# A change to a kernel

A Trainium2 kernel in Tile for eight cores. Each change is traced through the code before it is run; then its result is given, and at the end why.

## The inputs

From the reference program:

~~~python
kernel_name = 'mk_adaln_d1_jaxref_r8_0d9c51'
~~~

The reference program's inputs, by name, type and shape, before any split over the cores:

~~~text
L0_attn_x: bfloat16 [2, 1024, 256]
L0_attn_Wq: bfloat16 [256, 256]
L0_attn_bq: bfloat16 [256]
L0_attn_Wk: bfloat16 [256, 256]
L0_attn_bk: bfloat16 [256]
L0_attn_Wv: bfloat16 [256, 256]
L0_attn_bv: bfloat16 [256]
L0_attn_Wo: bfloat16 [256, 256]
L0_attn_bo: bfloat16 [256]
L0_ffn_gate_w: bfloat16 [32, 256]
L0_ffn_w1: bfloat16 [32, 256, 176]
L0_ffn_w2: bfloat16 [32, 176, 256]
L0_ffn_w3: bfloat16 [32, 256, 176]
L0_ffn_sw1: bfloat16 [256, 352]
L0_ffn_sw2: bfloat16 [352, 256]
L0_ffn_sw3: bfloat16 [256, 352]
L0_c: bfloat16 [2, 256]
L0_wmod: bfloat16 [256, 1536]
~~~

## The kernel

This version passes the check below.

~~~python
import numpy as np
import concourse.bass as bass
import concourse.tile as tile
from concourse import mybir
import ml_dtypes
BF = mybir.dt.bfloat16
F32 = mybir.dt.float32
ACTF = mybir.ActivationFunctionType
ALU = mybir.AluOpType
AX = mybir.AxisListType
GROUPS = [list(range(8))]
NE = 32
NI = 176
CAP = 256.0
TINY = float(np.finfo(np.float32).tiny)
def input_shard_spec():
    ax = ("core_a", "core_b", "hbm")
    return {
        "L0_attn_x": (None, ax, None),
        "L0_attn_Wq": (None, ax),
        "L0_attn_Wk": (None, ax),
        "L0_attn_Wv": (None, ax),
        "L0_attn_bq": (ax,),
        "L0_attn_bk": (ax,),
        "L0_ffn_w1": (ax, None, None),
        "L0_ffn_w3": (ax, None, None),
    }
def _tables():
    bf = ml_dtypes.bfloat16
    ratio = np.float32(2.0 ** (-8.0 / 16))
    slopes = (ratio ** np.arange(1, 17, dtype=np.float32)).astype(np.float32)
    dist = np.arange(1 - 1024, 1, dtype=np.float32)
    auxr = np.zeros((8, 7, 1024), np.float32)
    for g in range(8):
        auxr[g, 0] = 1.0
        for h in range(2):
            v = (np.float32(4.0) * slopes[2 * g + h] * dist).astype(np.float32)
            hi = v.astype(bf).astype(np.float32)
            r = v - hi
            mid = r.astype(bf).astype(np.float32)
            lo = r - mid
            auxr[g, 1 + 3 * h] = hi
            auxr[g, 2 + 3 * h] = mid
            auxr[g, 3 + 3 * h] = lo
    auxl = np.zeros((7, 128), np.float32)
    for h in range(2):
        q0, k0 = 32 * h, 64 + 32 * h
        auxl[0, q0 + 16:q0 + 19] = 1.0
        auxl[0, k0 + 19:k0 + 22] = 1.0
        auxl[1 + 3 * h, q0 + 19] = -1.0
        for i in range(3):
            auxl[1 + 3 * h + i, k0 + 16 + i] = 1.0
    cw = np.zeros((8, 2, 16), np.float32)
    for p in range(8):
        cw[p, 0, 0:8] = np.arange(8) < p
        cw[p, 1, 0:8] = 1.0
        cw[p, 1, 8:16] = np.arange(8) < p
    ident = np.eye(128, dtype=np.float32)
    neg = -30000.0
    mkk = np.tril(np.full((128, 128), neg, np.float32), -1)
    tri = np.triu(np.ones((128, 128), np.float32), 1)
    ones = np.ones((128, 128), np.float32)
    sel = np.zeros((128, 128), np.float32)
    for h in range(2):
        sel[32 * h:32 * h + 16, h] = 1.0
        sel[64 + 32 * h:64 + 32 * h + 16, 2 + h] = 1.0
    mats = np.stack([ident, mkk, ones, tri, sel, mkk.T], axis=1)
    cw = np.ascontiguousarray(np.broadcast_to(cw[:, None], (8, 128, 2, 16)))
    return auxr.astype(bf), auxl.astype(bf), cw, mats.astype(bf)
def kernel(tc, ins, outs):
    nc = tc.nc
    x = ins["L0_attn_x"]
    out = outs[0]
    auxr_np, auxl_np, cw_np, mats_np = _tables()
    auxr_d = nc.inline_tensor(auxr_np, name="auxrtab")
    auxl_d = nc.inline_tensor(auxl_np, name="auxltab")
    cw_d = nc.inline_tensor(cw_np, name="cwtab")
    negi_d = nc.inline_tensor(np.ascontiguousarray(np.broadcast_to(-np.arange(1, 33, dtype=np.float32), (128, 32))), name="negitab")
    mats_d = nc.inline_tensor(mats_np, name="matstab")
    from contextlib import ExitStack
    with ExitStack() as st:
        sb = st.enter_context(tc.sbuf_pool(name="sb", bufs=1))
        wk = st.enter_context(tc.sbuf_pool(name="wk", bufs=2))
        ps = st.enter_context(tc.psum_pool(name="ps", bufs=1))
        BANK = 2048
        def scores_tile(name):
            return ps.tile([128, 1024], F32, name=name, tag="S", bufs=2, offset=0)
        def hidden_tile(name):
            return ps.tile([128, 1024], F32, name=name, tag="hh", bufs=3, offset=0)
        def bank(name, tag, k, bufs=1, dt=F32):
            return ps.tile([128, 512 if dt == F32 else 1024], dt, name=name, tag=tag, bufs=bufs, offset=k * BANK)
        def coll(dst, src, **kw):
            with tc.collective(replica_groups=GROUPS, shared_outs=[dst], sems=1) as cc:
                (r,) = cc.sems
                inc = cc.remote_dma_broadcast_einops(dst, src, remote_sem=r, **kw)
                cc.wait_inc(r, inc, acquire=[dst])
        wz = sb.tile([128, 512], BF, name="wz")
        nc.vector.memset(wz[:], 0.0)
        xo = sb.tile([128, 2, 256], BF, name="xo")
        nc.sync.dma_start(out=xo[:], in_=x.rearrange("b p d -> p b d"))
        c2 = sb.tile([2, 256], BF, name="c2")
        nc.scalar.dma_start(out=c2[:], in_=ins["L0_c"][:, :])
        mats = sb.tile([128, 6, 128], BF, name="mats")
        nc.scalar.dma_start(out=mats[:], in_=mats_d[:, :, :])
        ident, mkk, ones, tri, sel, mkq = [mats[:, i, :] for i in range(6)]
        wmod = sb.tile([128, 2, 1536], BF, name="wmod")
        wmsrc = ins["L0_wmod"].rearrange("(j p) m -> p j m", p=128)
        nc.scalar.dma_start(out=wmod[:, :, 0:512], in_=wmsrc[:, :, 0:512])
        auxl = sb.tile([128, 128], BF, name="auxl")
        nc.vector.memset(auxl[:], 0.0)
        nc.scalar.dma_start(out=auxl[0:7, :], in_=auxl_d[:, :])
        brow = sb.tile([1, 2, 32], BF, name="brow")
        wqkv = sb.tile([128, 3, 2, 32], BF, name="wqkv")
        for i, n in enumerate(["Wq", "Wk", "Wv"]):
            nc.sync.dma_start(out=wqkv[:, i], in_=ins["L0_attn_" + n].rearrange("(j p) m -> p j m", p=128))
        for i, n in enumerate(["bq", "bk"]):
            nc.sync.dma_start(out=brow[:, i, :], in_=ins["L0_attn_" + n].rearrange("(o m) -> o m", o=1))
        w13m = sb.tile([128, 2, 4, 2, NI], BF, name="w13m")
        for wi, n in enumerate(["w1", "w3"]):
            nc.sync.dma_start(out=w13m[:, wi], in_=ins["L0_ffn_" + n].rearrange("e (p j) i -> p e j i", j=2))
        pid = nc.sync.partition_id()
        auxr = sb.tile([128, 1024], BF, name="auxr")
        nc.vector.memset(auxr[:], 0.0)
        nc.sync.dma_start(out=auxr[0:7, :], in_=auxr_d[bass.ds(pid, 1), :, :].rearrange("g p t -> p (g t)"))
        wo = sb.tile([128, 2, 256], BF, name="wo")
        bvc = sb.tile([128, 2], BF, name="bvc")
        bor = sb.tile([1, 256], BF, name="bor")
        gw = sb.tile([32, 256], BF, name="gw")
        cwt = sb.tile([128, 2, 16], F32, name="cwt")
        negi = sb.tile([128, 32], F32, name="negi")
        def load_small(_):
            return [
                nc.sync.dma_start(out=wmod[:, :, 512:1536], in_=wmsrc[:, :, 512:1536]),
                nc.sync.dma_start(out=wo[:], in_=ins["L0_attn_Wo"].rearrange("(j p) m -> p j m", p=128)),
                nc.sync.dma_start(out=bvc[:], in_=ins["L0_attn_bv"].rearrange("(j p) -> p j", p=128)),
                nc.sync.dma_start(out=bor[:], in_=ins["L0_attn_bo"].rearrange("(o m) -> o m", o=1)),
                nc.sync.dma_start(out=gw[:], in_=ins["L0_ffn_gate_w"][:, :]),
                nc.sync.dma_start(out=cwt[:], in_=cw_d[bass.ds(pid, 1), :, :, :].rearrange("g p a k -> p (g a) k")),
                nc.sync.dma_start(out=negi[:], in_=negi_d[:, :]),
            ]
        w13 = [sb.tile([128, 4, 8, 352], BF, name="w13q%d" % q) for q in range(2)]
        w13o = [sb.tile([128, 4, 352], BF, name="w13o%d" % q) for q in range(2)]
        w2s = sb.tile([128, 47, 256], BF, name="w2s")
        sw13 = sb.tile([128, 2, 2, 352], BF, name="sw13")
        w2flat = ins["L0_ffn_w2"].rearrange("e i d -> (e i) d").rearrange("(p c) d -> p c d", c=44)
        def load_shared(_):
            return [nc.sync.dma_start(out=sw13[:, wi], in_=ins["L0_ffn_" + n].rearrange("(p j) i -> p j i", j=2))
                    for wi, n in enumerate(["sw1", "sw3"])] + [
                nc.sync.dma_start(out=w2s[:, 44:46, :], in_=ins["L0_ffn_sw2"][0:256, :].rearrange("(c p) d -> p c d", p=128)),
                nc.sync.dma_start(out=w2s[0:96, 46, :], in_=ins["L0_ffn_sw2"][256:352, :])]
        def load_w2(q):
            return [nc.sync.dma_start(out=w2s[:, 22 * q:22 * q + 22, :], in_=w2flat[:, 22 * q:22 * q + 22, :])]
        def own_w13(q, wi, copy):
            for j in range(2):
                copy(out=w13o[q][:, 2 * wi + j, :].rearrange("p (e k c) -> p e k c", e=4, k=4),
                     in_=w13m[:, wi, :, j, :].rearrange("p e (k c) -> p e k c", k=4)[:, :, :, 22 * q:22 * q + 22])
        def send_w13(q, wi, n=1):
            coll(w13[q][:, 2 * wi:2 * wi + 2 * n], w13o[q][:, 2 * wi:2 * wi + 2 * n], repeat="R p a f -> S p a R f")
        mrk = sb.tile([1, 8], BF, name="mrk")
        def gated(slot, src, loads):
            m = nc.gpsimd.tensor_copy(out=mrk[:, slot:slot + 1], in_=src)
            for fn, i in loads:
                for d in fn(i):
                    tc.add_manual_dep(d.ins, m.ins.name, mybir.DependencyInfo(mybir.DependencyClass.Sync, mybir.DependencyReason.DATA), reason="weights behind the exchange")
        done = {}
        heap = []
        def start(t, gen):
            heap.append([t, len(heap), gen])
        def run():
            waiting = []
            now = 0.0
            while heap or waiting:
                assert heap, [w[0] for w in waiting]
                heap.sort(key=lambda e: (e[0], e[1]))
                t, i, gen = heap.pop(0)
                now = max(now, t)
                try:
                    r = next(gen)
                except StopIteration:
                    r = None
                if isinstance(r, str):
                    if r in done:
                        heap.append([now, i, gen])
                    else:
                        waiting.append((r, i, gen))
                elif r is not None:
                    heap.append([now + r, i, gen])
                for w in [w for w in waiting if w[0] in done]:
                    waiting.remove(w)
                    heap.append([now, w[1], w[2]])
        def half(name, dt=F32, late=False):
            t = bank(name, "ml", 7) if late else bank(name, "m", 5, 3)
            return t[:] if dt == F32 else t[:].bitcast(dt)
        st.enter_context(tc.manual_schedule())
        junk = sb.tile([1, 8], F32, name="junk")
        nc.vector.memset(junk[:], 0.0)
        nc.scalar.activation(junk[:], junk[:], ACTF.Tanh)
        mhalf = sb.tile([128, 8], F32, name="mhalf")
        nc.vector.memset(mhalf[:], -0.5)
        wqp = sb.tile([128, 2, 128], BF, name="wqp")
        nc.vector.memset(wqp[:], 0.0)
        vau, kz = [], []
        for b in range(2):
            v = sb.tile([128, 8, 2, 17], BF, name="vau%d" % b)
            nc.vector.memset(v[:], 1.0)
            vau.append(v)
            kz.append(sb.tile([128, 2, 1024], BF, name="kz%d" % b))
        nc.gpsimd.memset(kz[0][:], 0.0)
        th = sb.tile([2, 256], F32, name="th")
        nc.scalar.activation(th[:], c2[:], ACTF.Tanh, scale=0.5)
        sc = sb.tile([2, 256], BF, name="sc")
        def rstd(dst, var):
            nc.vector.tensor_scalar_add(out=dst, in0=var, scalar1=1e-5)
            nc.gpsimd.tensor_tensor(out=dst, in0=dst, in1=mhalf[:, 0:dst.shape[1]], op=ALU.pow)
        def warm(n):
            pw = half("pw")
            for i in range(n):
                nc.tensor.matmul(pw, lhsT=wz[:, 0:128], rhs=wz[:], start=True, stop=True)
        stt = sb.tile([128, 2, 6], F32, name="stt")
        mv = sb.tile([128, 2, 2], F32, name="mv")
        rs = sb.tile([128, 2], F32, name="rs")
        for b in range(2):
            nc.vector.bn_stats(out=stt[:, b, :], in_=xo[:, b, :])
        for b in range(2):
            nc.vector.bn_aggr(out=mv[:, b, :], in_=stt[:, b, :])
        rstd(rs[:], mv[:, :, 1])
        nc.gpsimd.memset(kz[1][:], 0.0)
        nc.vector.scalar_tensor_tensor(out=th[:], in0=th[:], scalar=1.0, in1=c2[:], op0=ALU.add, op1=ALU.mult)
        nc.vector.tensor_scalar_mul(out=sc[:], in0=th[:], scalar1=0.5)
        xn = sb.tile([128, 2, 256], BF, name="xn")
        for b in range(2):
            nc.vector.tensor_scalar(out=xn[:, b, :], in0=xo[:, b, :], scalar1=mv[:, b, 0:1], scalar2=rs[:, b:b + 1], op0=ALU.subtract, op1=ALU.mult)
        warm(11)
        ptp = half("ptp", BF)
        for j in range(2):
            nc.tensor.transpose(ptp[:, 4 * j:4 * j + 2], sc[:, j * 128:(j + 1) * 128], ident[0:2, 0:2])
        scT = sb.tile([128, 2, 2], BF, name="scT")
        nc.vector.tensor_copy(out=scT[:], in_=ptp[:, 0:8].rearrange("p (j k) -> p j k", j=2)[:, :, 0:2])
        pm1 = half("pm1")
        for k in range(4):
            for j in range(2):
                nc.tensor.matmul(pm1[:, 2 * k:2 * k + 2], lhsT=wmod[:, j, k * 128:(k + 1) * 128], rhs=scT[:, j, :], start=j == 0, stop=j == 1)
        sac = sb.tile([128, 2, 2], F32, name="sac")
        cac = sb.tile([128, 2, 2], F32, name="cac")
        pm1v = pm1[:, 0:8].rearrange("p (k j r) -> p k j r", k=2, j=2)
        nc.vector.tensor_copy(out=sac[:], in_=pm1v[:, 0])
        nc.vector.tensor_scalar_add(out=cac[:], in0=pm1v[:, 1], scalar1=1.0)
        hTall = []
        for b in range(2):
            pt = half("pt", BF)
            hTo = sb.tile([128, 2, 128], BF, name="hTo%d" % b)
            for j in range(2):
                nc.tensor.transpose(pt[:, j * 128:(j + 1) * 128], xn[:, b, j * 128:(j + 1) * 128], ident)
            for j in range(2):
                if (j + b) % 2 == 0:
                    nc.vector.tensor_scalar(out=hTo[:, j, :], in0=pt[:, j * 128:(j + 1) * 128], scalar1=cac[:, j, b:b + 1], scalar2=sac[:, j, b:b + 1], op0=ALU.mult, op1=ALU.add)
                else:
                    nc.scalar.activation(hTo[:, j, :], pt[:, j * 128:(j + 1) * 128], ACTF.Identity, scale=cac[:, j, b:b + 1], bias=sac[:, j, b:b + 1])
            ha = sb.tile([128, 8, 256], BF, name="hTall%d" % b)
            hTall.append((ha, hTo))
        def gather_h(b):
            ha, hTo = hTall[b]
            coll(ha[:], hTo[:].rearrange("p j t -> p (j t)"), repeat="R p f -> S p R f")
        gather_h(0)
        gated(3, hTall[1][1][0:1, 0, 0:1], [(load_small, 0)])
        gather_h(1)
        warm(10)
        for i in range(2):
            nc.vector.tensor_copy(
                out=wqp[:, :, 64 * i:64 * i + 64].rearrange("p j (h r) -> p j h r", h=2)[:, :, :, 0:16],
                in_=wqkv[:, i].rearrange("p j (h r) -> p j h r", h=2))
            nc.vector.tensor_copy(
                out=auxl[0:1, 64 * i:64 * i + 64].rearrange("p (h r) -> p h r", h=2)[:, :, 0:16],
                in_=brow[:, i, :].rearrange("p (h r) -> p h r", h=2))
        scB = sb.tile([128, 2, 2, 128], BF, name="scB")
        gab = sb.tile([128, 2, 2, 256], F32, name="gab")
        sbc = sb.tile([128, 2, 2], F32, name="sbc")
        cbc = sb.tile([128, 2, 2], F32, name="cbc")
        gT = sb.tile([128, 2, 32], BF, name="gT")
        bop = sb.tile([1, 256], BF, name="bop")
        gs = sb.tile([128, 2, 256], F32, name="gs")
        g2 = sb.tile([128, 2, 256], F32, name="g2")
        def gains(gi, off):
            pg = half("pg", late=gi == 1)
            for b in range(2):
                for j in range(2):
                    nc.tensor.matmul(pg[:, b * 256:(b + 1) * 256], lhsT=scB[:, j, b], rhs=wmod[:, j, off:off + 256], start=j == 0, stop=j == 1)
            pgv = pg.rearrange("p (b d) -> p b d", b=2)
            nc.vector.tensor_scalar_mul(out=g2[:], in0=pgv, scalar1=2.0)
            yield 0.8 + 0.8 * gi
            nc.vector.tensor_scalar(out=gs[:], in0=g2[:], scalar1=0.0, scalar2=-0.5, op0=ALU.is_ge, op1=ALU.add)
            yield 0.8 * gi
            nc.vector.scalar_tensor_tensor(out=g2[:], in0=g2[:], scalar=-1.0, in1=g2[:], op0=ALU.mult, op1=ALU.max)
            yield 0.8 * gi
            nc.vector.scalar_tensor_tensor(out=gab[:, gi], in0=g2[:], scalar=0.5, in1=gs[:], op0=ALU.max, op1=ALU.mult)
        def mod2():
            for j in range(2):
                nc.vector.tensor_copy(out=scB[:, j], in_=scT[:, j, :].unsqueeze(2).to_broadcast([128, 2, 128]))
            yield from gains(0, 512)
            yield 1.0
            pm2 = half("pm2")
            for k, off in enumerate([768, 1024]):
                for jd in range(2):
                    for j in range(2):
                        nc.tensor.matmul(pm2[:, (2 * k + jd) * 2:(2 * k + jd) * 2 + 2],
                                         lhsT=wmod[:, j, off:off + 256].rearrange("p (q j) -> p j q", j=2)[:, jd, :],
                                         rhs=scT[:, j, :], start=j == 0, stop=j == 1)
            pm2v = pm2[:, 0:8].rearrange("p (k j r) -> p k j r", k=2, j=2)
            nc.vector.tensor_copy(out=sbc[:], in_=pm2v[:, 0])
            nc.vector.tensor_scalar_add(out=cbc[:], in0=pm2v[:, 1], scalar1=1.0)
            yield 0.8
            pgt = half("pgt", BF)
            for j in range(2):
                nc.tensor.transpose(pgt[:, j * 32:(j + 1) * 32], gw[:, :].rearrange("e (q j) -> e j q", j=2)[:, j, :], ident[0:32, 0:32])
            nc.vector.tensor_copy(out=gT[:], in_=pgt[:, 0:64].rearrange("p (j e) -> p j e", j=2))
            yield 0.8
            pbo = half("pbo")
            for j in range(2):
                nc.tensor.matmul(pbo[0:1, 0:256], lhsT=bvc[:, j:j + 1], rhs=wo[:, j, :], start=j == 0, stop=False)
            nc.tensor.matmul(pbo[0:1, 0:256], lhsT=ones[0:1, 0:1], rhs=bor[:, :], start=False, stop=True)
            nc.vector.tensor_copy(out=bop[:], in_=pbo[0:1, 0:256])
            yield 1.0
        def mod3():
            yield "wg0"
            yield 4.0
            yield from gains(1, 1280)
        ENG = [mybir.EngineType.PE, mybir.EngineType.Activation, mybir.EngineType.DVE]
        qT = [sb.tile([128, 1024], BF, name="qk%d" % b) for b in range(2)]
        kT = kz
        sq = [sb.tile([128, 1024], BF, name="sq%d" % b) for b in range(2)]
        oks = [sb.tile([1, 1], mybir.dt.int32, name="ok%d" % b) for b in range(2)]
        def qkv(b):
            ha = hTall[b][0]
            pqks = []
            for hf in range(2):
                cs = slice(hf * 512, hf * 512 + 512)
                pqk = half("pqk")
                nc.tensor.matmul(pqk, lhsT=auxl[:, :], rhs=auxr[:, cs], start=True, stop=False)
                for j in range(2):
                    nc.tensor.matmul(pqk.rearrange("p (r t) -> p r t", r=4), lhsT=wqp[:, j, :],
                                     rhs=ha[:, 4 * hf:4 * hf + 4, j * 128:(j + 1) * 128], start=False, stop=j == 1)
                nc.vector.tensor_copy(out=qT[b][:, cs], in_=pqk)
                if b == 0:
                    nc.scalar.copy(kT[b][0:32, 0, cs], pqk[64:96, :])
                    pqks.append(pqk)
                yield 0.7
            if b == 0:
                for hf in range(2):
                    cs = slice(hf * 512, hf * 512 + 512)
                    nc.vector.tensor_copy(out=kT[b][32:64, 1, cs], in_=pqks[hf][96:128, :])
            else:
                for h in range(2):
                    nc.gpsimd.tensor_copy(out=kT[b][32 * h:32 * h + 32, h, :], in_=qT[b][64 + 32 * h:96 + 32 * h, :])
            pv = half("pv")
            for t in range(8):
                for j in range(2):
                    nc.tensor.matmul(pv[:, t * 32:(t + 1) * 32], lhsT=ha[:, t, j * 128:(j + 1) * 128], rhs=wqkv[:, 2, j], start=j == 0, stop=j == 1)
            nc.vector.tensor_copy(out=vau[b][:, :, :, 0:16], in_=pv[:, 0:256].rearrange("p (t h r) -> p t h r", t=8, h=2))
            done["qkv%d" % b] = 1
        def scores_ok(b):
            yield "qkv%d" % b
            nc.vector.tensor_tensor(out=sq[b][:], in0=qT[b][:], in1=qT[b][:], op=ALU.mult)
            yield 0.8
            pn = half("pn")
            for t in range(8):
                nc.tensor.matmul(pn[:, t * 4:t * 4 + 4], lhsT=sq[b][:, t * 128:(t + 1) * 128], rhs=sel[:, 0:4], start=True, stop=True)
            mx = sb.tile([128, 2], BF, name="mx%d" % b)
            nc.vector.tensor_reduce(out=mx[:], in_=pn[:, 0:32].rearrange("p (t w h) -> p w t h", w=2, h=2), axis=AX.XY, op=ALU.max)
            yield 0.8
            for w in range(2):
                nc.tensor.matmul(pn[0:1, 128 + w * 128:256 + w * 128], lhsT=mx[:, w:w + 1], rhs=ident, start=True, stop=True)
            m1 = sb.tile([1, 2], F32, name="m1%d" % b)
            nc.vector.tensor_reduce(out=m1[:], in_=pn[0:1, 128:384].rearrange("p (w t) -> p w t", w=2), axis=AX.X, op=ALU.max)
            nc.vector.scalar_tensor_tensor(out=m1[:, 0:1], in0=m1[:, 0:1], scalar=1.0, in1=m1[:, 1:2], op0=ALU.mult, op1=ALU.mult)
            nc.vector.tensor_scalar(out=oks[b][:], in0=m1[:, 0:1], scalar1=57600.0, scalar2=None, op0=ALU.is_le)
            done["ok%d" % b] = 1
        def attend_true_max(b, ctx, pcs):
            sp = scores_tile("sp")
            mcol = wk.tile([128, 8, 128], BF, name="mcol", bufs=1)
            nc.vector.memset(mcol[:], 0.0)
            for h in range(2):
                for qi in range(8):
                    n = (qi + 1) * 128
                    for c0 in range(0, n, 512):
                        w = min(512, n - c0)
                        nc.tensor.matmul(sp[:, c0:c0 + w], lhsT=qT[b][:, qi * 128:(qi + 1) * 128], rhs=kT[b][:, h, c0:c0 + w], start=True, stop=True)
                    nc.vector.tensor_tensor(out=sp[:, n - 128:n], in0=sp[:, n - 128:n], in1=mkq, op=ALU.add)
                    mf = wk.tile([128, 1], F32, name="mf")
                    nc.vector.tensor_reduce(out=mf[:], in_=sp[:, 0:n], axis=AX.X, op=ALU.max)
                    c = 32 * h + 20
                    nc.vector.tensor_copy(out=mcol[:, qi, c:c + 1], in_=mf[:])
                    nc.vector.tensor_tensor(out=mcol[:, qi, c + 1:c + 2], in0=mf[:], in1=mcol[:, qi, c:c + 1], op=ALU.subtract)
            for hf in range(2):
                for t in range(4):
                    nc.tensor.matmul(sp[:, t * 128:(t + 1) * 128], lhsT=mcol[:, 4 * hf + t, :], rhs=ident, start=True, stop=True)
                hs = slice(hf * 512, hf * 512 + 512)
                nc.vector.tensor_tensor(out=qT[b][:, hs], in0=qT[b][:, hs], in1=sp[:, 0:512], op=ALU.subtract)
            cx = wk.tile([64, 1024], BF, name="cx", bufs=1)
            for c in range(2):
                for h in range(2):
                    for ki in range(4 * c + 4):
                        k0 = ki * 128
                        q0 = max(c * 512, k0)
                        n = c * 512 + 512 - q0
                        nc.tensor.matmul(sp[:, 0:n], lhsT=kT[b][:, h, k0:k0 + 128], rhs=qT[b][:, q0:q0 + n], start=True, stop=True)
                        if q0 == k0:
                            nc.vector.tensor_tensor(out=sp[:, 0:128], in0=sp[:, 0:128], in1=mkk, op=ALU.add)
                        p = wk.tile([128, 1024], BF, name="pTs", tag="pT%d" % (7 + ki % 2), bufs=1)
                        nc.scalar.activation(p[:, 0:n], sp[:, 0:n], ACTF.Exp, scale=0.25)
                        nc.tensor.matmul(pcs[32 * h:32 * h + 17, q0 - c * 512:512], lhsT=vau[b][:, ki, h, :], rhs=p[:, 0:n], start=ki == 0, stop=ki == 4 * c + 3)
                    nc.vector.tensor_copy(out=cx[32 * h:32 * h + 17, c * 512:c * 512 + 512], in_=pcs[32 * h:32 * h + 17, :])
            pcx = sp[:].bitcast(BF)
            pcxv = pcx[:, 0:512].rearrange("p (t r) -> p t r", t=8)
            for t in range(8):
                for h in range(2):
                    hs = slice(32 * h, 32 * h + 17)
                    nc.tensor.transpose(pcxv[:, t, 32 * h:32 * h + 17], cx[hs, t * 128:(t + 1) * 128], ident[hs, hs])
            for h in range(2):
                rlf = wk.tile([128, 8], F32, name="rl")
                nc.vector.reciprocal(out=rlf[:], in_=pcxv[:, :, 32 * h + 16])
                nc.vector.tensor_tensor(out=ctx[:, :, 16 * h:16 * h + 16], in0=pcxv[:, :, 32 * h:32 * h + 16],
                                        in1=rlf[:].unsqueeze(2).to_broadcast([128, 8, 16]), op=ALU.mult)
        ctxs = [sb.tile([128, 8, 32], BF, name="ctx%d" % b) for b in range(2)]
        COMBOS = [[(0, 0)], [(0, 1), (0, 7)], [(0, 2), (0, 6)], [(0, 3), (0, 5)], [(0, 4), (1, 4)],
                  [(1, 0)], [(1, 1), (1, 7)], [(1, 2), (1, 6)], [(1, 3), (1, 5)]]
        def attend(b):
            q, ctx = qT[b], ctxs[b]
            yield "qkv%d" % b
            if b:
                yield "exp0"
            pT = {}
            pctx = bank("pctx", "pctx", 4)
            pcv = [pctx[:, 136 * h:136 * h + 136].rearrange("p (t r) -> p t r", t=8) for h in range(2)]
            def scores(ci):
                sp = scores_tile("sp")
                off = 0
                for h, ki in COMBOS[ci]:
                    n = 1024 - ki * 128
                    c0 = 0
                    while c0 < n:
                        w = min(n - c0, 512 - (off + c0) % 512)
                        first = c0 == 0
                        nc.tensor.matmul(sp[:, off + c0:off + c0 + w], lhsT=kT[b][:, h, ki * 128:(ki + 1) * 128],
                                         rhs=q[:, ki * 128 + c0:ki * 128 + c0 + w], start=True, stop=not first)
                        if first:
                            nc.tensor.matmul(sp[:, off:off + 128], lhsT=ident, rhs=mkk, start=False, stop=True)
                        c0 += w
                    off += n
                p = wk.tile([128, 1024], BF, name="pT%d" % ci, tag="pT%d" % ci, bufs=1)
                nc.scalar.activation(p[:, 0:off], sp[:, 0:off], ACTF.Exp, scale=0.25)
                off = 0
                for h, ki in COMBOS[ci]:
                    pT[(h, ki)] = p[:, off:off + 1024 - ki * 128]
                    off += 1024 - ki * 128
            def values(h, q0, q1):
                for qi in range(q0, q1):
                    for kk in range(qi + 1):
                        nc.tensor.matmul(pcv[h][:, qi, :], lhsT=pT[(h, kk)][:, (qi - kk) * 128:(qi - kk + 1) * 128],
                                         rhs=vau[b][:, kk, h, :], start=kk == 0, stop=kk == qi)
                if q1 == 8:
                    rl = wk.tile([128, 8], F32, name="rl")
                    nc.vector.reciprocal(out=rl[:], in_=pcv[h][:, :, 16])
                    nc.vector.tensor_tensor(out=ctx[:, :, 16 * h:16 * h + 16], in0=pcv[h][:, :, 0:16],
                                            in1=rl[:].unsqueeze(2).to_broadcast([128, 8, 16]), op=ALU.mult)
            for ci in range(9):
                scores(ci)
                yield 0.95
                if ci == 6:
                    values(0, 0, 5)
                elif ci == 7:
                    values(0, 5, 8)
            done["exp%d" % b] = 1
            yield 0.5 if b else 1.2
            values(1, 0, 5)
            yield 0.3
            values(1, 5, 8)
            yield "ok%d" % b
            yield 0.3
            okr = nc.values_load(oks[b][0:1, 0:1], engines=ENG)
            with tc.If(okr < 1):
                attend_true_max(b, ctxs[b], pctx)
            done["ctx%d" % b] = 1
        x1 = sb.tile([128, 2, 256], F32, name="x1")
        h2T = [sb.tile([128, 2, 128], BF, name="h2T%d" % b) for b in range(2)]
        wg = [sb.tile([128, 32], F32, name="wg%d" % b) for b in range(2)]
        wrep = [sb.tile([128, 128], BF, name="wrep%d" % b) for b in range(2)]
        cna = [sb.tile([128, 8, 32], BF, name="cna%d" % b) for b in range(2)]
        def mid(b):
            yield "ctx%d" % b
            cr = sb.tile([128, 8, 32], BF, name="cr%d" % b)
            coll(cr[:], ctxs[b][:], rearrange="R p S f -> S p R f")
            if b == 0:
                send_w13(1, 0, 2)
            else:
                done["cr1"] = 1
            yield 2.0
            cT = sb.tile([128, 256], BF, name="cT%d" % b)
            pct = half("pct", BF, late=b == 1)
            for j in range(2):
                nc.tensor.transpose(pct[:, j * 128:(j + 1) * 128], cr[:, 4 * j:4 * j + 4, :].rearrange("p r f -> p (r f)"), ident)
            nc.vector.tensor_copy(out=cT[:], in_=pct[:, 0:256])
            yield 0.7
            po = half("po", late=b == 1)
            nc.tensor.matmul(po[:, 0:256], lhsT=ones[0:1, :], rhs=bop[:, :], start=True, stop=False)
            for j in range(2):
                nc.tensor.matmul(po[:, 0:256], lhsT=cT[:, j * 128:(j + 1) * 128], rhs=wo[:, j, :], start=False, stop=j == 1)
            xx = x1[:, b, :]
            nc.vector.tensor_tensor(out=xx, in0=po[:, 0:256], in1=gab[:, 0, b, :], op=ALU.mult)
            nc.vector.tensor_tensor(out=xx, in0=xx, in1=xo[:, b, :], op=ALU.add)
            stt = sb.tile([128, 6], F32, name="sttb%d" % b)
            mv = sb.tile([128, 2], F32, name="mvb%d" % b)
            rs = sb.tile([128, 1], F32, name="rsb%d" % b)
            nc.vector.bn_stats(out=stt[:], in_=xx)
            nc.vector.bn_aggr(out=mv[:], in_=stt[:])
            rstd(rs[:], mv[:, 1:2])
            yield 1.9
            xn2 = sb.tile([128, 2, 128], BF, name="xn2%d" % b)
            nc.vector.tensor_scalar(out=xn2[:].rearrange("p j q -> p q j"), in0=xx, scalar1=mv[:, 0:1], scalar2=rs[:], op0=ALU.subtract, op1=ALU.mult)
            yield 0.8
            pt2 = half("pt2", BF, late=b == 1)
            for j in range(2):
                nc.tensor.transpose(pt2[:, j * 128:(j + 1) * 128], xn2[:, j, :], ident)
            for j in range(2):
                nc.vector.tensor_scalar(out=h2T[b][:, j, :], in0=pt2[:, j * 128:(j + 1) * 128],
                                        scalar1=cbc[:, j, b:b + 1], scalar2=sbc[:, j, b:b + 1], op0=ALU.mult, op1=ALU.add)
            done["h2T%d" % b] = 1
            yield 0.9
            plg = half("plg", late=b == 1)
            for j in range(2):
                nc.tensor.matmul(plg[:, 0:32], lhsT=h2T[b][:, j, :], rhs=gT[:, j, :], start=j == 0, stop=j == 1)
            ew = sb.tile([128, 32], F32, name="ew%d" % b)
            mk = sb.tile([128, 32], BF, name="mk%d" % b)
            m8 = sb.tile([128, 8], F32, name="m8%d" % b)
            nm = sb.tile([128, 1], F32, name="nm%d" % b)
            ssum = sb.tile([128, 1], F32, name="ssum%d" % b)
            key = sb.tile([128, 32], F32, name="key%d" % b)
            nc.vector.tensor_reduce(out=nm[:], in_=plg[:, 0:32], axis=AX.X, op=ALU.max, negate=True)
            nc.scalar.activation(ew[:], plg[:, 0:32], ACTF.Exp, bias=nm[:], accum_out=ssum[:])
            yield 1.6 * b + 0.1
            nc.vector.reciprocal(out=ssum[:], in_=ssum[:])
            nc.vector.tensor_scalar(out=ew[:], in0=ew[:], scalar1=ssum[:], scalar2=None, op0=ALU.mult)
            nc.vector.scalar_tensor_tensor(out=key[:], in0=ew[:], scalar=TINY, in1=negi[:], op0=ALU.is_lt, op1=ALU.mult)
            nc.vector.tensor_tensor(out=key[:], in0=key[:], in1=ew[:], op=ALU.add)
            nc.vector.max(out=m8[:], in_=key[:])
            nc.vector.tensor_scalar(out=mk[:], in0=key[:], scalar1=m8[:, 5:6], scalar2=None, op0=ALU.is_ge)
            yield 2.0
            pcn = half("pcn", late=b == 1)
            nc.tensor.matmul(pcn[:, 0:32], lhsT=ones, rhs=mk[:], start=True, stop=True)
            nc.tensor.matmul(pcn[:, 32:64], lhsT=tri, rhs=mk[:], start=True, stop=True)
            cnt = sb.tile([128, 32], BF, name="cnt%d" % b)
            bas = sb.tile([128, 32], F32, name="bas%d" % b)
            bas2 = sb.tile([128, 32], F32, name="basl%d" % b)
            nc.vector.tensor_copy(out=cnt[:], in_=pcn[:, 0:32])
            nc.vector.tensor_copy(out=bas2[:], in_=pcn[:, 32:64])
            coll(cna[b][:], cnt[:], repeat="R p f -> S p R f")
            done["cna%d" % b] = 1
            nc.vector.tensor_tensor(out=wg[b][:], in0=ew[:], in1=mk[:], op=ALU.mult)
            yield 2.0 + 0.2 * b
            tmpc = sb.tile([128, 32, 8 + 8 * b], F32, name="tmpc%d" % b)
            for bb in range(b + 1):
                nc.vector.tensor_tensor(out=tmpc[:, :, 8 * bb:8 * bb + 8], in0=cna[bb][:].rearrange("p r e -> p e r"),
                                        in1=cwt[:, b, 8 * bb:8 * bb + 8].unsqueeze(1).to_broadcast([128, 32, 8]), op=ALU.mult)
            yield 0.5
            nc.vector.tensor_reduce(out=bas[:], in_=tmpc[:], axis=AX.X, op=ALU.add)
            yield 0.5
            nc.vector.tensor_tensor(out=bas[:], in0=bas2[:], in1=bas[:], op=ALU.add)
            wgb = sb.tile([128, 32, 4], BF, name="wgb%d" % b)
            nc.vector.scalar_tensor_tensor(out=wgb[:], in0=bas[:].unsqueeze(2).to_broadcast([128, 32, 4]), scalar=CAP, in1=wg[b][:].unsqueeze(2).to_broadcast([128, 32, 4]), op0=ALU.is_lt, op1=ALU.mult)
            yield 1.0
            pwr = half("pwr", late=True)
            nc.tensor.matmul(pwr[:, 0:128], lhsT=wgb[:].rearrange("p e k -> p (e k)"), rhs=ident, start=True, stop=True)
            yield 0.5
            nc.vector.tensor_copy(out=wrep[b][:], in_=pwr[:, 0:128])
            done["wg%d" % b] = 1
        every = sb.tile([128, 2, 8, 256], BF, name="every")
        def experts(b):
            yield "h2T%d" % b
            yield "moe0" if b else "ctx1"
            slots, hid = {}, {}
            st8 = {"n": 0}
            def lhs(wi, j, c):
                if c >= 44:
                    w = min(128, 352 - (c - 44) * 128)
                    return sw13[:, wi, j, (c - 44) * 128:(c - 44) * 128 + w], w
                return w13[c // 22][:, 2 * wi + j].rearrange("p r f -> p (r f)")[:, c % 22:2816:22], 128
            def chunks(g):
                return [44, 45, 46] if g == 0 else list(range(4 * g - 4, 4 * g))
            def l1(g):
                hh = hidden_tile("hh")
                for wi in range(2):
                    for i, c in enumerate(chunks(g)):
                        for j in range(2):
                            lw, w = lhs(wi, j, c)
                            nc.tensor.matmul(hh[0:w, wi * 512 + i * 128:wi * 512 + (i + 1) * 128], lhsT=lw, rhs=h2T[b][:, j, :], start=j == 0, stop=j == 1)
                sl = wk.tile([128, 512], BF, name="silu", bufs=3)
                if g == 0:
                    nc.scalar.activation(sl[:, 0:256], hh[:, 0:256], ACTF.Silu)
                    nc.scalar.activation(sl[0:96, 256:384], hh[0:96, 256:384], ACTF.Silu)
                else:
                    nc.scalar.activation(sl[:], hh[:, 0:512], ACTF.Silu)
                slots[g] = (hh, sl)
            def gate(g):
                hh, sl = slots.pop(g)
                hw = wk.tile([128, 512], BF, name="hw", bufs=12)
                hid[g] = hw
                if g == 0:
                    nc.vector.tensor_tensor(out=hw[:, 0:256], in0=hh[:, 512:768], in1=sl[:, 0:256], op=ALU.mult)
                    nc.vector.tensor_tensor(out=hw[0:96, 256:384], in0=hh[0:96, 768:896], in1=sl[0:96, 256:384], op=ALU.mult)
                else:
                    nc.vector.tensor_tensor(out=hw[:], in0=hh[:, 512:1024], in1=sl[:], op=ALU.mult)
            def route(g):
                hv = hid[g][:].rearrange("p (c t) -> p c t", c=4)
                nc.vector.tensor_tensor(out=hv, in0=hv, in1=wrep[b][:].unsqueeze(1).to_broadcast([128, 4, 128]), op=ALU.mult)
            def l2(g):
                hw = hid.pop(g)
                for i, c in enumerate(chunks(g)):
                    w = 96 if c == 46 else 128
                    nc.tensor.matmul(y[:, 0:256], lhsT=hw[0:w, i * 128:(i + 1) * 128], rhs=w2s[0:w, c, :], start=st8["n"] == 0, stop=st8["n"] == 46)
                    st8["n"] += 1
            LAG = 4
            y = None
            known = False
            routed = 1
            for n in range(12 + LAG):
                if n < 12:
                    l1(n)
                if n >= LAG and not known:
                    yield "wg%d" % b
                    known = True
                if 0 < n < 13:
                    gate(n - 1)
                if known:
                    for _ in range(2):
                        if routed < min(n, 12):
                            route(routed)
                            routed += 1
                if n > LAG:
                    if y is None:
                        yield "y0" if b else "ctx1"
                        y = bank("y", "y", 6)
                    l2(n - LAG - 1)
                if n == 11:
                    done["moe%d" % b] = 1
                yield 1.58 if LAG < n < 12 else 1.1 if n < 12 else 0.55
            l2(11)
            assert st8["n"] == 47
            yield 0.3
            yo = wk.tile([128, 256], F32, name="yo")
            ob = wk.tile([128, 256], BF, name="ob")
            nc.vector.tensor_tensor(out=yo[:], in0=y[:, 0:256], in1=gab[:, 1, b, :], op=ALU.mult)
            nc.vector.tensor_tensor(out=ob[:], in0=yo[:], in1=x1[:, b, :], op=ALU.add)
            done["y%d" % b] = 1
            coll(every[:, b], ob[:], repeat="R p f -> S p R f")
            ov = out[b].rearrange("(r p) d -> p r d", p=128)
            nc.sync.dma_start(out=ov[:, 0:4], in_=every[:, b, 0:4, :])
            (nc.scalar if b else nc.sync).dma_start(out=ov[:, 4:8], in_=every[:, b, 4:8, :])
        def w_first():
            for wi in range(2):
                own_w13(0, wi, nc.vector.tensor_copy)
            send_w13(0, 0, 2)
            gated(0, hTall[1][0][0:1, 0, 0:1], [(load_shared, 0), (load_w2, 0)])
            yield 7.0
            for wi in range(2):
                own_w13(1, wi, nc.gpsimd.tensor_copy)
            yield "cna0"
            gated(2, cna[0][0:1, 0, 0:1], [(load_w2, 1)])
        start(18.9, qkv(0))
        start(22.3, attend(0))
        start(18.0, w_first())
        start(23.0, scores_ok(0))
        start(23.6, qkv(1))
        start(26.6, scores_ok(1))
        start(25.0, attend(1))
        start(27.0, mod2())
        start(33.5, mod3())
        start(28.0, mid(0))
        start(30.0, mid(1))
        start(30.0, experts(0))
        start(30.0, experts(1))
        run()
~~~

## The check

Each version is built for the chip and then run in the instruction-level simulator with its race detector on. The run must end, and the outputs must be finite and agree with the reference within bounds. A version can fail by a data race, a semaphore race, a deadlock, NaN or inf, wrong values, a read of memory that it has not written, or a refusal by the build. The simulator fills memory that was never written with NaN and refuses most reads of bytes that still belong to an earlier tile. Tile gives a tile its slot at its first write; tiles of one tag take their slots in the order in which the code first writes them, while other ready work may be reordered; a deadlock over slots is found when the kernel is built.

## Change 1, to the kernel above

~~~diff
--- before.py
+++ after.py
@@ -149,7 +149,8 @@
                 nc.sync.dma_start(out=w2s[:, 44:46, :], in_=ins["L0_ffn_sw2"][0:256, :].rearrange("(c p) d -> p c d", p=128)),
                 nc.sync.dma_start(out=w2s[0:96, 46, :], in_=ins["L0_ffn_sw2"][256:352, :])]
         def load_w2(q):
-            return [nc.sync.dma_start(out=w2s[:, 22 * q:22 * q + 22, :], in_=w2flat[:, 22 * q:22 * q + 22, :])]
+            c = slice(0, 11) if q == 0 else slice(11, 44)
+            return [nc.sync.dma_start(out=w2s[:, c, :], in_=w2flat[:, c, :])]
         def own_w13(q, wi, copy):
             for j in range(2):
                 copy(out=w13o[q][:, 2 * wi + j, :].rearrange("p (e k c) -> p e k c", e=4, k=4),
@@ -416,21 +417,22 @@
                     hs = slice(32 * h, 32 * h + 17)
                     nc.tensor.transpose(pcxv[:, t, 32 * h:32 * h + 17], cx[hs, t * 128:(t + 1) * 128], ident[hs, hs])
             for h in range(2):
-                rlf = wk.tile([128, 8], F32, name="rl")
+                rlf = wk.tile([128, 8], F32, name="rlf")
                 nc.vector.reciprocal(out=rlf[:], in_=pcxv[:, :, 32 * h + 16])
                 nc.vector.tensor_tensor(out=ctx[:, :, 16 * h:16 * h + 16], in0=pcxv[:, :, 32 * h:32 * h + 16],
                                         in1=rlf[:].unsqueeze(2).to_broadcast([128, 8, 16]), op=ALU.mult)
         ctxs = [sb.tile([128, 8, 32], BF, name="ctx%d" % b) for b in range(2)]
         COMBOS = [[(0, 0)], [(0, 1), (0, 7)], [(0, 2), (0, 6)], [(0, 3), (0, 5)], [(0, 4), (1, 4)],
                   [(1, 0)], [(1, 1), (1, 7)], [(1, 2), (1, 6)], [(1, 3), (1, 5)]]
+        VALUES = [[(0, 0)], [(0, 1), (0, 7)], [(0, 2), (0, 6)], [(0, 3), (0, 5)], [(0, 4)],
+                  [(1, 0), (1, 4)], [(1, 1), (1, 7)], [(1, 2), (1, 6)], [(1, 3), (1, 5)]]
         def attend(b):
             q, ctx = qT[b], ctxs[b]
             yield "qkv%d" % b
             if b:
                 yield "exp0"
             pT = {}
-            pctx = bank("pctx", "pctx", 4)
-            pcv = [pctx[:, 136 * h:136 * h + 136].rearrange("p (t r) -> p t r", t=8) for h in range(2)]
+            pcv = []
             def scores(ci):
                 sp = scores_tile("sp")
                 off = 0
@@ -452,30 +454,36 @@
                 for h, ki in COMBOS[ci]:
                     pT[(h, ki)] = p[:, off:off + 1024 - ki * 128]
                     off += 1024 - ki * 128
-            def values(h, q0, q1):
-                for qi in range(q0, q1):
-                    for kk in range(qi + 1):
-                        nc.tensor.matmul(pcv[h][:, qi, :], lhsT=pT[(h, kk)][:, (qi - kk) * 128:(qi - kk + 1) * 128],
-                                         rhs=vau[b][:, kk, h, :], start=kk == 0, stop=kk == qi)
-                if q1 == 8:
-                    rl = wk.tile([128, 8], F32, name="rl")
-                    nc.vector.reciprocal(out=rl[:], in_=pcv[h][:, :, 16])
-                    nc.vector.tensor_tensor(out=ctx[:, :, 16 * h:16 * h + 16], in0=pcv[h][:, :, 0:16],
-                                            in1=rl[:].unsqueeze(2).to_broadcast([128, 8, 16]), op=ALU.mult)
+            left = [[ki + 1 for ki in range(8)] for _ in range(2)]
+            def values(h, ki):
+                for qi in range(ki, 8):
+                    left[h][qi] -= 1
+                    nc.tensor.matmul(pcv[h][:, qi, :], lhsT=pT[(h, ki)][:, (qi - ki) * 128:(qi - ki + 1) * 128],
+                                     rhs=vau[b][:, ki, h, :], start=False, stop=not any(map(sum, left)))
             for ci in range(9):
                 scores(ci)
                 yield 0.95
-                if ci == 6:
-                    values(0, 0, 5)
-                elif ci == 7:
-                    values(0, 5, 8)
+                if ci == 2:
+                    if b:
+                        yield "ctx0"
+                    pctx = bank("pctx", "pctx", 4)
+                    pcv += [pctx[:, 136 * h:136 * h + 136].rearrange("p (t r) -> p t r", t=8) for h in range(2)]
+                    nc.tensor.matmul(pctx[:, 0:272], lhsT=wz[:, 0:128], rhs=wz[:, 0:272], start=True, stop=False)
+                if ci > 1:
+                    for h, ki in VALUES[ci - 2]:
+                        values(h, ki)
             done["exp%d" % b] = 1
-            yield 0.5 if b else 1.2
-            values(1, 0, 5)
-            yield 0.3
-            values(1, 5, 8)
+            for ci in (7, 8):
+                yield 0.1 if b else 0.95
+                for h, ki in VALUES[ci]:
+                    values(h, ki)
+            pv4 = pctx[:, 0:272].rearrange("p (h t r) -> p t h r", h=2, t=8)
+            rl = wk.tile([128, 8, 2], F32, name="rl")
+            nc.vector.reciprocal(out=rl[:], in_=pv4[:, :, :, 16])
+            nc.vector.tensor_tensor(out=ctx[:].rearrange("p t (h r) -> p t h r", h=2), in0=pv4[:, :, :, 0:16],
+                                    in1=rl[:].unsqueeze(3).to_broadcast([128, 8, 2, 16]), op=ALU.mult)
             yield "ok%d" % b
-            yield 0.3
+            yield 0.1 if b else 0.7
             okr = nc.values_load(oks[b][0:1, 0:1], engines=ENG)
             with tc.If(okr < 1):
                 attend_true_max(b, ctxs[b], pctx)
@@ -493,7 +501,7 @@
                 send_w13(1, 0, 2)
             else:
                 done["cr1"] = 1
-            yield 2.0
+            yield 2.6
             cT = sb.tile([128, 256], BF, name="cT%d" % b)
             pct = half("pct", BF, late=b == 1)
             for j in range(2):
@@ -569,7 +577,6 @@
             yield 1.0
             pwr = half("pwr", late=True)
             nc.tensor.matmul(pwr[:, 0:128], lhsT=wgb[:].rearrange("p e k -> p (e k)"), rhs=ident, start=True, stop=True)
-            yield 0.5
             nc.vector.tensor_copy(out=wrep[b][:], in_=pwr[:, 0:128])
             done["wg%d" % b] = 1
         every = sb.tile([128, 2, 8, 256], BF, name="every")
@@ -664,14 +671,14 @@
                 own_w13(1, wi, nc.gpsimd.tensor_copy)
             yield "cna0"
             gated(2, cna[0][0:1, 0, 0:1], [(load_w2, 1)])
-        start(18.9, qkv(0))
-        start(22.3, attend(0))
+        start(18.4, qkv(0))
+        start(20.6, attend(0))
         start(18.0, w_first())
-        start(23.0, scores_ok(0))
-        start(23.6, qkv(1))
-        start(26.6, scores_ok(1))
+        start(26.0, scores_ok(0))
+        start(23.8, qkv(1))
+        start(29.0, scores_ok(1))
         start(25.0, attend(1))
-        start(27.0, mod2())
+        start(28.0, mod2())
         start(33.5, mod3())
         start(28.0, mid(0))
         start(30.0, mid(1))
~~~

### Trace

1. Hunks, in order.
- `load_w2`: splits of `w2s` columns 22/22 become 11/33.
- `attend_true_max`: name `rl` becomes `rlf` in pool `wk`.
- New list `VALUES`; `pctx` (PSUM bank 4, tag `pctx`) is allocated at `ci == 2`, after `"ctx0"` for b=1.
- `values(h, ki)` loops by key block with `start=False`; a zero matmul opens columns 0:272; one normalisation serves both heads through `pv4`, and `rl` is [128,8,2].
- `mid`: 2.0 becomes 2.6, and the yield before the `wrep` copy is gone.
- Start times move for `qkv`, `attend`, `scores_ok`, `mod2`. These change the order of writes to tags `m`, `ml`, `hh`, `S`.

2. `load_w2`. q=0 covers columns 0..10 and q=1 covers 11..43, so all 44 are written, and 44..46 come from `load_shared`. Is any column read before the load is traced? `l2(g)` reads chunks 4g-4..4g-1, so column 11 is first read by g=3 (8..11), at n=8. `experts(0)` stops at n=4 on `yield "wg%d" % b`. `wg0` follows `cna0` in `mid(0)` by several yields. `w_first` parks on `"cna0"` at 25.0, and is requeued as soon as `cna0` is done, so its DMA is traced before `mid(0)` resumes. The write precedes the reads, and Tile supplies the wait.

3. Coverage of `VALUES`. The entries are (0,0); (0,1),(0,7); (0,2),(0,6); (0,3),(0,5); (0,4); (1,0),(1,4); (1,1),(1,7); (1,2),(1,6); (1,3),(1,5): sixteen pairs, each once. Is each `pT` ready? At ci=2, `VALUES[0]` needs combo 0. At ci=6, (0,4) needs combo 4. At ci=7, (1,0) and (1,4) need combos 5 and 4. At ci=8, combo 6. The tail loop takes 7 and 8. Every source was produced earlier.

4. Accumulation. `nc.tensor.matmul(pctx[:, 0:272], ..., start=True, stop=False)` multiplies `wz` by `wz`, which was memset to zero. Out is [128,272], within one bank. The PSUM page of the Trainium skill says a first matmul clears the bits of the bank in the written quadrants and sets those of its own columns, and a matmul without the flag adds where the bit is set. The zero matmul covers 2*136 = 272 columns on all 128 partitions, and no later `start=True` touches bank 4 before the read. All 72 value matmuls therefore add onto zero. For qi=7 the sum takes ki 0..7; for qi=0 only ki=0, with `lhsT` slice 0:128. For ki=7 the piece is `pT[(h,7)][:, 0:128]`, which has length 1024-896 = 128. The slices are right.

5. The stop flag. `left[h][qi]` starts at qi+1 and drops once for each ki<=qi, so each reaches 0. `not any(map(sum, left))` is true only on the 72nd matmul. That stop names 17 columns although 272 are read. The same skill page says `last_mm` has no observable effect on hardware, and the values do not depend on it.

6. Normalisation operands. `"p (h t r) -> p t h r"` with h=2, t=8 gives r=17 and strides 17, 136, 1. `pv4[:, :, :, 16]` is [128,8,2], as `rl` is. The product has output strides 32, 16, 1, in0 [128,8,2,16] in PSUM, and in1 a stride-0 broadcast of SBUF. That is one PSUM tensor input. Three free dimensions fit the three-dimensional patterns of `tensor_tensor`, partitions being counted separately. `rl` is written just before. `rlf` is written by its own reciprocal before its use. The added SBUF is under a few hundred bytes before padding.

7. The runner's times decide order. `qkv(0)`: 18.4, 19.1, 19.8 (done). `attend(0)`: scores at 20.6 up to 28.2, `exp0` at 29.15, tail values at 30.1 and 31.05, then +0.7, so `ctx0` at 31.75 (`ok0` came at 27.6). `attend(1)`: scores 0, 1, 2 at 29.15, 30.1, 31.05; at 32.0 `ctx0` is present; scores 8 at 36.75; `exp1` 37.7; `ctx1` 38.0 (`ok1` came at 30.6). Nothing that leads to `ctx0` waits on `attend(1)`, so the new wait cannot cycle.

8. Slot `pctx`, one buffer. b=1's first write is traced at 32.0, after b=0's reads at 31.05 and the `If` at 31.75. All accessors of the old tile precede it. For `pT7` and `pT8`: b=0 reads at 30.1 and 31.05, `attend_true_max(0)` uses them at 31.75, b=1 writes at 35.8 and 36.75. No tile needs an access traced behind its successor.

9. Tag `m` (banks 5 to 7, three slots). Does a held tile block? `qkv(0)` holds two `pqk` to 19.8 and then takes `pv`: three slots, with no other user before 20.6. `pn` for b=0 is held 26.8 to 27.6, while `qkv(1)` ended at 25.2 and `mod2` starts at 28.0. `pn` for b=1 is held 29.8 to 30.6, during which only `pm2` at 29.8 is allocated; at 30.6 `scores_ok(1)` has the lower index and goes first. No block.

10. Overlap of `hh` with `m`. `experts(0)` now starts at 38.0: hh0 38.0, hh1 39.1, hh2 40.2, and `gate(2)` at 41.3. The third `hh` slot is banks 4 and 5. `mid(0)`: `pct` 34.35, `po` 35.05, `pt2` 37.75, `plg` 38.65, `pcn` 40.75. So `pcn` falls inside the life of hh2, which the older times did not allow (there `pcn` came at 41.05 and hh2 at 42.7). If `pcn` took bank 5, its copies would precede `gate(2)` on VectorE and the slot would wait on an instruction behind it: a deadlock.

11. Which bank does `pcn` take? Counting `m` tiles: two `pw`, `ptp`, `pm1`, two `pt` make 6; `qkv` makes 12; two `pn`, `pg`, `pm2`, `pgt`, `pbo` make 18; `pct`, `po`, `pt2`, `plg` make 22; `pcn` is the 23rd. In rotation its slot is 22 mod 3 = 1, bank 6. If instead any free slot is taken, bank 5 is held by hh2 and another serves. `plg`, the 22nd, is in bank 5 at 38.65, and its reads are traced before hh2. `y` takes bank 6 only at n=5, after `wg0` at 44.75. The collision is missed.

12. Later `hh`. hh3 and hh4 wait for `wg0` in slots 0 and 1 (banks 0 to 3). `pwr` is in bank 7, and `S` and `pctx` are finished by 38.0. Tag `ml` has one buffer, and with the `pwr` yield gone each use is written and read in one step: `mid(1)` at 40.6, 41.3, 44.0, 44.9, 48.6, `pwr` at 44.75 and 52.8, `mod3` at 48.75. No tile is held across another's write.

13. Exchange order: h gathers, `w13` half 0, `cr0`, `w13` half 1, `cr1` at 38.0, `cna0` at 40.75, `cna1` at 48.6, and last the two gathers into `every`. All cores run one program, and each exchange is opened with `sems=1`. `bop` (31.4), `gab` (28.8) and `gT` (30.6) all precede their readers in `mid(0)`.

14. Weighing. No fault follows. The riskiest new access is `pcn` beside hh2, closed by `bank(name, "m", 5, 3)` with the 23rd tile in bank 6. The accumulation onto a zeroed bank is sound. The forecast is a pass, with the remaining doubt on slot placement.

Verdict before the run: it passes the check (chance of passing: 86 in 100).

### Result

The version passed the check.

## Why change 1 passed

A near version deadlocked:

~~~text
concourse.bass_interp.DeadlockException: Deadlock detected!
Tile pctx_518 (needed by I-519, InstMatmult from kernel.py::469) is waiting for a slot of tag 'pctx' (without tag= or offset=, a tile's tag is its name) of pool 'ps' (bufs=1); all of that tag's slots are held by pctx_326.
If the tiles on a line above must be live at the same time, raise bufs= for their tag or give some of them another tag.
If tiles on the same bytes must be live at the same time, give one of them other bytes, for example with offset= or a larger ring window.
Core 0, ins I-521, InstMatmult from kernel.py::446 deadlocked waiting for instruction I-519, InstMatmult from kernel.py::469 to start in instruction I-521
[cut]
~~~

From that version to this one (the hunks that bear on the fault; 2 others are left out):

~~~diff
--- before.py
+++ after.py
@@ -433,6 +433,5 @@
                 yield "exp0"
             pT = {}
-            pctx = bank("pctx", "pctx", 4)
-            pcv = [pctx[:, 136 * h:136 * h + 136].rearrange("p (t r) -> p t r", t=8) for h in range(2)]
+            pcv = []
             def scores(ci):
                 sp = scores_tile("sp")
@@ -462,18 +461,16 @@
                     nc.tensor.matmul(pcv[h][:, qi, :], lhsT=pT[(h, ki)][:, (qi - ki) * 128:(qi - ki + 1) * 128],
                                      rhs=vau[b][:, ki, h, :], start=False, stop=not any(map(sum, left)))
-            def normalize(h):
-                rl = wk.tile([128, 8], F32, name="rl")
-                nc.vector.reciprocal(out=rl[:], in_=pcv[h][:, :, 16])
-                nc.vector.tensor_tensor(out=ctx[:, :, 16 * h:16 * h + 16], in0=pcv[h][:, :, 0:16],
-                                        in1=rl[:].unsqueeze(2).to_broadcast([128, 8, 16]), op=ALU.mult)
-            nc.tensor.matmul(pctx[:, 0:272], lhsT=wz[:, 0:128], rhs=wz[:, 0:272], start=True, stop=False)
             for ci in range(9):
                 scores(ci)
                 yield 0.95
+                if ci == 2:
+                    if b:
+                        yield "ctx0"
+                    pctx = bank("pctx", "pctx", 4)
+                    pcv += [pctx[:, 136 * h:136 * h + 136].rearrange("p (t r) -> p t r", t=8) for h in range(2)]
+                    nc.tensor.matmul(pctx[:, 0:272], lhsT=wz[:, 0:128], rhs=wz[:, 0:272], start=True, stop=False)
                 if ci > 1:
                     for h, ki in VALUES[ci - 2]:
                         values(h, ki)
-                    if ci == 7:
-                        normalize(0)
             done["exp%d" % b] = 1
             for ci in (7, 8):
~~~

Tag `pctx` has one buffer in bank 4, and both `attend` generators write it. By Tile's stated rule, a tile gets its slot at its first write, and tiles of one tag are first written in code order. With `tc.manual_schedule()` keeping PE in the written order, batch 1's first write must therefore be traced after batch 0's last access.

That first write is now the zero matmul `nc.tensor.matmul(pctx[:, 0:272], ..., start=True, stop=False)`, which stands after `if b:` / `yield "ctx0"`. `ctx0` is set only after batch 0's tail values, its normalisation and the `tc.If` that passes `pctx` on. By the printed yields, `ctx0` comes at 31.75 and the write at 32.0.

The near version issued the same matmul before the `ci` loop, with `yield "exp0"` as the last wait ahead of it. `exp0` is set before the tail loop `for ci in (7, 8)`, so batch 0 still had value matmuls and reads to trace. The message fits: `pctx_518` (I-519) waits for the slot held by `pctx_326`, and I-521 waits behind I-519. Counted from the hunk headers, the near version's line 469 is the zero matmul and its line 446 is the score matmul in `scores`, so I-519 is batch 1's zero matmul and I-521 a score matmul queued behind it.

The original kernel also called `bank("pctx", "pctx", 4)` early. What protected it was that its first write came in `values(0, 0, 5)` at `ci == 6`, about 37.5, after `ctx0` at 32.65.

On a chip. No chip run of this version is shown, and a pass in the simulator leaves that open.

The trace in hindsight. The forecast was right. Step 8 decided it, on step 7's times: b=1 first writes `pctx` at 32.0, behind every access of b=0. 

Step 11 rests partly on a guess: "In rotation its slot is 22 mod 3 = 1, bank 6". The count of 23 is right, but no printed line shows that slots rotate. Step 14 ranks that access as the riskiest, while the near run shows that `pctx` was the place that broke.

The result settles that no slot deadlock arises under `m`, `hh` or `pctx` in this build; it does not show which bank `pcn` took.

To carry over. When a change moves the first write of a single-buffer tile earlier, such as an opening zero matmul, check that it is traced after the last access of that tag's previous tile; here that means waiting for `ctx0`, since `exp0` comes too soon.
